# A change to a kernel

A Trainium2 kernel in raw Bass. Each change is traced through the code before it is run; then its result is given, and at the end why.

## The inputs

From the reference program:

~~~python
kernel_name = 'mk_xattn_seq_d1_seqx_r2_e184a8'
~~~

The reference program's inputs, by name, type and shape:

~~~text
x: float32 [2, 2048, 640]
ctx_2048: float32 [2, 154, 1024]
L0_xattn_Wq: float32 [640, 640]
L0_xattn_Wk: float32 [640, 1024]
L0_xattn_Wv: float32 [640, 1024]
L0_xattn_Wk_ip: float32 [640, 1024]
L0_xattn_Wv_ip: float32 [640, 1024]
L0_xattn_Wo: float32 [640, 640]
L0_xattn_bo: float32 [640]
~~~

## The kernel

This version passes the check below. Parts that the changes do not touch are left out, as marked.

~~~python
from contextlib import ExitStack
import numpy as np
import concourse.bass as bass
from concourse import mybir
ACT = mybir.ActivationFunctionType
ALU = mybir.AluOpType
AXIS = mybir.AxisListType
F32 = mybir.dt.float32
F32R = mybir.dt.float32r
P = 128
BATCHES, SEQ, C, CTX_C = 2, 2048, 640, 1024
HEADS, KEYS, BRANCHES = 20, 77, 2
D = C // HEADS
SCALE = float(np.float32(1.0) / np.sqrt(np.float32(D)))
GROUP = P // D
GROUPS = C // P
CTX_CHUNKS = CTX_C // P
N = 256
SUB = N // P
TILES = BATCHES * SEQ // N
STEPS = TILES // BATCHES
UNITS = TILES * GROUPS
BLK = GROUP * KEYS
SHIFT_ROW = 3 * D
STACK = SHIFT_ROW + BRANCHES
PASSES = 3
STEPS_OF_PRODUCT = PASSES * GROUPS
MAXES = SUB * BRANCHES
A_ITEMS = MAXES + 1
SPREAD_LAG = 5
OUT_LAG = 10
HALF = D // 2
WARM_UP = 7
PIECES = [(0, 1), (1, 2), (2, 4), (4, 6), (6, 8)]
DMA = 16
# ... lines 36 to 39 left out
        self.batch, self.g = divmod(c, GROUPS)
        self.slot = c % 2
        self.fixed = isinstance(self.t, int)
    def plus(self, k):
        return Unit(self.t, self.c + k)
    def tile_plus(self, k):
        return Unit(self.t, self.c - self.g + k * GROUPS)
    def number(self, scale=1, plus=0):
        return self.t * (GROUPS * BATCHES * scale) + (self.c * scale + plus)
    def tile(self, scale=1, plus=0):
        return self.t * (BATCHES * scale) + (self.batch * scale + plus)
    def uses_of_slot(self, scale=1):
        return self.t * (GROUPS * BATCHES // 2 * scale) + (self.c // 2 + 1) * scale
    def exists(self):
        return not self.fixed or 0 <= self.t < STEPS
def wait(eng, sem, value):
    if not isinstance(value, int) or value > 0:
        eng.wait_ge(sem, value)
def build(nc, x_d, ctx_d, wq_d, wk_d, wv_d, wo_d, bo_d, out_d):
    with ExitStack() as stack:
        def sbuf(name, shape, dt=F32, scope=stack):
            return scope.enter_context(nc.sbuf_tensor(name, shape, dt))
        def psum(name):
            return stack.enter_context(nc.psum_tensor(name, [P, 512], F32))
        def sem(name):
            return stack.enter_context(nc.semaphore(name))
# ... lines 66 to 70 left out
        wq_lo = sbuf("wq_lo", [P, GROUPS, C], F32R)
        wo_lo = sbuf("wo_lo", [P, GROUPS, C], F32R)
        k_stack = sbuf("k_stack", [P, BRANCHES, HEADS, BATCHES, KEYS], F32R)
        k_diag = sbuf("k_diag", [P, BRANCHES, GROUPS, BATCHES, GROUP, KEYS], F32R)
        v = sbuf("v", [P, BRANCHES, BATCHES, C])
        bo = sbuf("bo", [P, GROUPS])
        ident = sbuf("ident", [P, P])
# ... lines 78 to 84 left out
        q_hi = sbuf("q_hi", [P, 2, N], F32R)
        q_stack = sbuf("q_stack", [P, 2, GROUP, N], F32R)
        row_max = sbuf("row_max", [P, 2, BRANCHES, GROUP, SUB])
# ... lines 88 to 104 left out
        x_ps = psum("x_ps")
        a_ps = [psum("a_ps0"), psum("a_ps1")]
        b_ps = [psum("b_ps0"), psum("b_ps1")]
# ... lines 108 to 114 left out
        wv_loaded = [[sem(f"wv_loaded{br}_{n}") for n in range(len(PIECES))] for br in range(BRANCHES)]
        wq_hi_done, wq_lo_done = sem("wq_hi_done"), sem("wq_lo_done")
        wo_hi_done, wo_lo_done = sem("wo_hi_done"), sem("wo_lo_done")
        zeroed = sem("zeroed")
        consts = sem("consts")
        low_rows_done = sem("low_rows_done")
        shift_done = sem("shift_done")
        rows_picked = sem("rows_picked")
        k_acc = sem("k_acc")
        k_hi_done = sem("k_hi_done")
        k_lo_done = sem("k_lo_done")
        k_copied = [sem(f"k_copied{n}") for n in range(2)]
# ... lines 127 to 134 left out
        q_hi_done = sem("q_hi_done")
        q_top_done = sem("q_top_done")
        q_low_done = sem("q_low_done")
        q_third = [sem(f"q_third{s}") for s in range(2)]
        a_ready, a_drained = sem("a_ready"), sem("a_drained")
        max_in = [sem(f"max_in{s}") for s in range(2)]
        b_ready, b_drained = sem("b_ready"), sem("b_drained")
        pv_ready = sem("pv_ready")
# ... lines 143 to 147 left out
        scaled_done = sem("scaled_done")
        y_done = sem("y_done")
# ... lines 150 to 154 left out
        stored = sem("stored")
        INV_STEPS = 3
        K_ITEMS = BRANCHES * GROUPS
        k_banks = [a_ps, b_ps]
        v_banks = [[pv_ps, sum_ps], b_ps]
        turn_banks = [x_ps, pv_ps, sum_ps]
        def group_cols(g):
            return slice(g // 2 * BATCHES * KEYS, (g // 2 + 1) * BATCHES * KEYS)
        LAST = Unit(STEPS - 1, GROUPS)
        last_out = [x_ps, pv_ps, x_ps, pv_ps, x_ps, *a_ps, *b_ps, q_ps]
        LAST_CHUNKS = [LAST.plus(m) for m in range(-GROUPS, GROUPS)]
        def last_place(c):
            return x_raw[:, c.g, :] if c.number() >= LAST.number() else res[:, c.g, :]
        block = stack.enter_context(nc.Block())
        def stages(emit):
            def pair(t):
                for c in range(GROUPS * BATCHES):
                    emit(Unit(t, c))
            pair(0)
            with emit.engine.Fori(1, STEPS - 1) as t:
                pair(t)
            pair(STEPS - 1)
        @block.sync
        def _(sp):
# ... lines 179 to 192 left out
            pieces(wv_d, 0, wv_loaded, range(4, len(PIECES)))
            sp.dma_start(bo[:], bo_d).then_inc(bo_loaded, DMA)
            sp.wait_ge(k_acc, 2)
            pieces(wv_d, 1, wv_loaded)
            sp.dma_start(wo_raw[:], wo_d).then_inc(wo_loaded, DMA)
            sp.wait_ge(x_lo_done, 1)
            sp.dma_start(x_raw[:], x_d[0, 1]).then_inc(x_loaded, DMA)
            def maxima(u):
                wait(sp, a_drained, u.number(A_ITEMS, A_ITEMS))
                sp.dma_start(q_stack[SHIFT_ROW:STACK, u.slot].bitcast(F32),
                             max_rows[:, u.slot, :].bitcast(F32)).then_inc(max_in[u.slot], DMA)
            def store(c):
                wait(sp, y_added, c.number(1, 1))
                sp.dma_start(out_d[c.t, c.batch, :, c.g, :], res[:, c.g, :]).then_inc(stored, DMA)
            def load_residual(c):
                wait(sp, stored, c.number(DMA, (1 - GROUPS) * DMA))
                if c.fixed and c.number() == 0:
                    sp.wait_ge(v_acc, BRANCHES)
# ... lines 211 to 215 left out
            def emit(u):
                ahead = u.tile_plus(2)
                if u.plus(1).exists():
                    maxima(u.plus(1))
                if u.plus(2).exists():
                    third_block(u.plus(2))
                if u.plus(-OUT_LAG).exists():
                    store(u.plus(-OUT_LAG))
                if u.plus(GROUPS - OUT_LAG).exists():
                    load_residual(u.plus(GROUPS - OUT_LAG))
                if u.g == 2 and ahead.exists():
                    wait(sp, x_lo_done, u.tile(1, 2))
                    sp.dma_start(x_raw[:], x_d[ahead.t, ahead.batch]).then_inc(x_loaded, DMA)
# ... lines 229 to 238 left out
        def _(pool):
            nc.gpsimd.memset(ident[:], 0.0).then_inc(consts, 1)
            pool.wait_ge(consts, 1)
            nc.gpsimd.affine_select(out=ident[:], in_=ident[:], compare_op=ALU.not_equal, fill=1.0, base=0,
                                    pattern=[[-1, P]], channel_multiplier=1).then_inc(consts, 1)
            nc.gpsimd.memset(sum_one[:], 0.0).then_inc(consts, 1)
            nc.gpsimd.memset(sum_first[:], 1.0).then_inc(consts, 1)
            pool.wait_ge(consts, 4)
            nc.gpsimd.memset(sum_one[:, D - 1:2 * D:HALF], 1.0).then_inc(consts, 1)
            for c in (0, HALF):
                nc.gpsimd.memset(sum_first[:, c + 1:c + BRANCHES * GROUPS], 0.0).then_inc(consts, 1)
            nc.gpsimd.memset(k_diag[:, 1].bitcast(F32), 0.0).then_inc(zeroed, 1)
            nc.gpsimd.memset(spread[:].bitcast(F32), 0.0).then_inc(consts, 1)
            for step, row in enumerate((0, HALF)):
                pool.wait_ge(consts, 8 + step)
                nc.gpsimd.affine_select(out=spread[:], in_=spread[:], compare_op=ALU.not_equal, fill=1.0, base=-row,
                                        pattern=[[-1, BRANCHES * GROUPS], [-D, GROUP], [0, D]],
                                        channel_multiplier=1).then_inc(consts, 1)
            def split_x(u):
                wait(pool, x_hi_done, u.tile(1, 1))
                nc.gpsimd.tensor_tensor(x_lo[:, u.batch], x_raw[:], x_hi[:, u.batch].bitcast(F32),
                                        ALU.subtract).then_inc(x_lo_done, 1)
            def add_branches(u):
                wait(pool, scaled_done, u.number(1, 1))
                s = u.slot
                nc.gpsimd.tensor_tensor(scaled[:, s, 0:N], scaled[:, s, 0:N], scaled[:, s, N:2 * N],
                                        ALU.add).then_inc(attn_done, 1)
            def attn_low(u):
                wait(pool, attn_hi_done, u.number(1, 1))
                nc.gpsimd.tensor_tensor(attn_lo[:, u.batch, u.g, :], scaled[:, u.slot, 0:N],
                                        attn_hi[:, u.batch, u.g, :].bitcast(F32), ALU.subtract).then_inc(attn_lo_done, 1)
            def add_residual(c):
                wait(pool, y_done, c.number(1, 1))
                wait(pool, res_loaded[c.g], c.tile(DMA, DMA))
                nc.gpsimd.tensor_tensor(res[:, c.g, :], y[:, c.slot, :], res[:, c.g, :], ALU.add).then_inc(y_added, 1)
            def emit(u):
                ahead, norm, chunk = u.tile_plus(1), u.plus(-1 - SPREAD_LAG), u.plus(-OUT_LAG)
                if norm.exists():
                    add_branches(norm)
                    attn_low(norm)
                if u.g == 1 and ahead.exists() and not (u.fixed and u.number() == 1):
                    split_x(ahead)
                if chunk.exists():
                    add_residual(chunk)
            split_x(Unit(0, 0))
            split_x(Unit(0, GROUPS))
            emit.engine = pool
            stages(emit)
            add_branches(LAST.plus(-1))
            attn_low(LAST.plus(-1))
            add_branches(LAST)
            for g in range(GROUPS):
                if g + 1 < GROUPS:
                    add_branches(LAST.plus(g + 1))
                attn_low(LAST.plus(g))
        @block.scalar
        def _(act):
            def q_high(u):
                wait(act, q_acc, u.number(1, 1))
                wait(act, a_ready, u.number(A_ITEMS, -A_ITEMS))
                wait(act, q_low_done, u.number(1, -1))
                nc.scalar.activation(q_hi[:, u.slot, :], q_ps[:, 0:N], ACT.Copy).then_inc(q_hi_done, 1)
            def q_top(u):
                wait(act, b_ready, u.number(GROUP, -GROUP))
                wait(act, q_hi_done, u.number(1, 1))
                for j in range(GROUP):
                    done = nc.scalar.activation(q_stack[0:D, u.slot, j, :],
                                                q_hi[j * D:(j + 1) * D, u.slot, :].bitcast(F32), ACT.Copy)
                done.then_inc(q_top_done, 1)
            def exp(u, j):
                wait(act, b_ready, u.number(GROUP, j + 1))
                if j == 0:
                    wait(act, pv_ready, u.number())
                nc.scalar.activation(probs[0:KEYS, j, :], b_ps[j % 2][0:KEYS, :], ACT.Exp).then_inc(b_drained, 1)
            def keep_pv(u):
                wait(act, pv_ready, u.number(1, 1))
                wait(act, scaled_done, u.number(1, 1 - SPREAD_LAG))
                nc.scalar.activation(pv_sb[:, u.g, :], pv_ps[:], ACT.Copy).then_inc(pv_drained, 1)
            def split_x(u):
                wait(act, x_loaded, u.tile(DMA, DMA))
                wait(act, q_acc, u.number(1, -GROUPS))
                nc.scalar.activation(x_hi[:, u.batch], x_raw[:], ACT.Copy).then_inc(x_hi_done, 1)
            def keep_sums(u):
                wait(act, pv_ready, u.number(1, GROUPS))
                wait(act, inv_done, u.tile(INV_STEPS))
                nc.scalar.activation(inv[:], sum_ps[:, 0:N], ACT.Copy).then_inc(sums_kept, 1)
            def add_bias(c):
                wait(act, out_ready, c.number(1, 1))
                nc.scalar.activation(y[:, c.slot, :], x_ps[:, 0:N], ACT.Identity, bias=bo[:, c.g:c.g + 1]).then_inc(y_done, 1)
            def attn_high(u):
                wait(act, attn_done, u.number(1, 1))
                nc.scalar.activation(attn_hi[:, u.batch, u.g, :], scaled[:, u.slot, 0:N], ACT.Copy).then_inc(attn_hi_done, 1)
            def emit(u):
                before, ahead, nxt = u.tile_plus(-1), u.tile_plus(2), u.plus(2)
                norm, chunk = u.plus(-1 - SPREAD_LAG), u.plus(-OUT_LAG)
                exp(u, 0)
                exp(u, 1)
                if u.plus(-1).exists():
                    keep_pv(u.plus(-1))
                if u.g == 0 and before.exists():
                    keep_sums(before)
                exp(u, 2)
                if norm.exists():
                    attn_high(norm)
                exp(u, 3)
                if nxt.exists():
                    q_high(nxt)
                    q_top(nxt)
                if chunk.exists():
                    add_bias(chunk)
                if u.g == GROUPS - 1 and ahead.exists():
                    split_x(ahead)
                if u.fixed and u.number() == 0:
                    split_x(Unit(0, GROUPS))
                if u.fixed and u.number() in range(GROUPS):
                    weight_high(wo_hi[:, u.g], wo_raw[:, u.g], wo_loaded, wo_hi_done)
            def weight_high(hi, raw, loaded, done):
                act.wait_ge(loaded, DMA)
                nc.scalar.activation(hi, raw, ACT.Copy).then_inc(done, 1)
            def keys_high(item):
                br, g = divmod(item, GROUPS)
                act.wait_ge(k_acc, br + 1)
                if g >= 2:
                    act.wait_ge(k_lo_done, item - 1)
                for j in range(GROUP):
                    rows = slice(j * D, (j + 1) * D)
                    done = nc.scalar.activation(
                        k_diag[rows, br, g, :, j, :],
                        k_banks[br][g % 2][rows, group_cols(g)].rearrange("p (b n) -> p b n", b=BATCHES),
                        ACT.Copy, scale=SCALE)
                done.then_inc(k_hi_done, 1)
            def keys_top(item):
                br, g = divmod(item, GROUPS)
                act.wait_ge(k_hi_done, item + 1)
                for j in range(GROUP):
                    nc.scalar.activation(k_stack[0:D, br, g * GROUP + j],
                                         k_diag[j * D:(j + 1) * D, br, g, :, j, :].bitcast(F32),
                                         ACT.Copy).then_inc(k_copied[0], 1)
            def keep_v(br):
                act.wait_ge(v_acc, br + 1)
                nc.scalar.activation(v_chan[br][:, 0::2],
                                     v_banks[br][0][:, 0:3 * BATCHES * KEYS].rearrange("p (g n) -> p g n", g=3),
                                     ACT.Copy).then_inc(v_kept[0], 1)
            def place_v(item):
                br, g = divmod(item, GROUPS)
                act.wait_ge(v_turned, item + 1)
                nc.scalar.activation(v[0:KEYS, br, :, g * P:(g + 1) * P],
                                     turn_banks[item % 3][0:KEYS, 0:BATCHES * P].rearrange("p (b c) -> p b c", b=BATCHES),
                                     ACT.Copy).then_inc(v_done[0], 1)
            act.wait_ge(consts, 2)
            act.wait_ge(shift_done, 1)
            for br in range(BRANCHES):
                nc.scalar.activation(k_stack[SHIFT_ROW:STACK, br], k_stack[SHIFT_ROW:STACK, br].bitcast(F32), ACT.Copy,
                                     scale=ident[SHIFT_ROW:STACK, SHIFT_ROW + br:SHIFT_ROW + br + 1]).then_inc(rows_picked, 1)
            act.wait_ge(zeroed, 2)
            text_items, ip_items = range(GROUPS), range(GROUPS, K_ITEMS)
            for item in text_items:
                keys_high(item)
# ... lines 397 to 422 left out
                attn_high(LAST.plus(g))
        @block.vector
        def _(dve):
            nc.vector.memset(k_diag[:, 0].bitcast(F32), 0.0).then_inc(zeroed, 1)
            nc.vector.memset(k_stack[SHIFT_ROW:STACK].bitcast(F32), -1.0).then_inc(shift_done, 1)
            nc.vector.memset(v[64:P], 0.0).then_inc(v_zeroed, 1)
            dve.wait_ge(consts, 2)
            nc.vector.tensor_reduce(low_rows[:], ident[:].rearrange("p (j d) -> p j d", j=GROUP)[:, :, HALF:], AXIS.XY,
                                    ALU.add, negate=True).then_inc(low_rows_done, 1)
            def weight_low(hi, raw, lo, hi_done, count, done):
                dve.wait_ge(hi_done, count)
                nc.vector.tensor_tensor(lo, raw, hi.bitcast(F32), ALU.subtract).then_inc(done, 1)
            def q_low(u):
                wait(dve, q_hi_done, u.number(1, 1))
                wait(dve, b_ready, u.number(GROUP, -GROUP))
                for j in range(GROUP):
                    rows = slice(j * D, (j + 1) * D)
                    done = nc.vector.tensor_tensor(q_stack[D:2 * D, u.slot, j, :], q_ps[rows, 0:N],
                                                   q_hi[rows, u.slot, :].bitcast(F32), ALU.subtract)
                done.then_inc(q_low_done, 1)
            def max_piece(u, k):
                sub, br = divmod(k, BRANCHES)
                wait(dve, a_ready, u.number(A_ITEMS, k + 1))
                bank = a_ps[(u.c * A_ITEMS + k) % 2]
                nc.vector.tensor_reduce(row_max[:, u.slot, br, :, sub],
                                        bank[:, 0:BLK].rearrange("p (j n) -> p j n", j=GROUP), AXIS.X,
                                        ALU.max).then_inc(a_drained, 1)
            def max_turned(u):
                wait(dve, a_ready, u.number(A_ITEMS, A_ITEMS))
                wait(dve, max_in[u.slot], u.uses_of_slot(DMA) - DMA)
                nc.vector.tensor_copy(max_rows[:, u.slot, :],
                                      a_ps[(u.c * A_ITEMS + MAXES) % 2][0:BRANCHES * SUB * GROUP, 0:P]).then_inc(a_drained, 1)
            def invert_sums(u):
                wait(dve, sums_kept, u.tile(1, 1))
                nc.vector.reciprocal(inv[:], inv[:]).then_inc(inv_done, 1)
                wait(dve, inv_spread, u.number())
                wait(dve, inv_done, u.tile(INV_STEPS, 1))
                nc.vector.tensor_copy(inv_hi[:], inv[:]).then_inc(inv_done, 1)
                wait(dve, inv_done, u.tile(INV_STEPS, 2))
                nc.vector.scalar_tensor_tensor(out=inv_parts[:], in0=inv_hi[:].bitcast(F32), scalar=low_rows[:],
                                               in1=inv[:], op0=ALU.mult, op1=ALU.add).then_inc(inv_done, 1)
            def normalise(u, bank=x_ps):
                wait(dve, inv_spread, u.number(1, 1))
                wait(dve, pv_drained, u.number(1, 1))
                wait(dve, attn_lo_done, u.number(1, -1))
                nc.vector.tensor_tensor(scaled[:, u.slot, :], bank[:], pv_sb[:, u.g, :],
                                        ALU.mult).then_inc(scaled_done, 1)
            def finish_last(n):
                c = LAST_CHUNKS[n]
                dve.wait_ge(out_ready, c.number(1, 1))
                if c.number() < LAST.number():
                    dve.wait_ge(res_loaded[c.g], c.tile(DMA, DMA))
                nc.vector.scalar_tensor_tensor(out=last_place(c), in0=last_out[n][:, 0:N], scalar=bo[:, c.g:c.g + 1],
                                               in1=last_place(c), op0=ALU.add, op1=ALU.add).then_inc(last_added, 1)
            def emit(u):
                norm, nxt = u.plus(-1 - SPREAD_LAG), u.plus(1)
                if norm.exists():
                    normalise(norm)
                if nxt.exists():
                    for k in range(MAXES):
                        max_piece(nxt, k)
                    max_turned(nxt)
                if u.g == 0 and u.tile_plus(-1).exists():
                    invert_sums(u.tile_plus(-1))
                if u.plus(2).exists():
                    q_low(u.plus(2))
                if u.fixed and u.number() in range(GROUPS):
                    weight_low(wo_hi[:, u.g], wo_raw[:, u.g], wo_lo[:, u.g], wo_hi_done, u.g + 1, wo_lo_done)
            def keys_low(item):
                br, g = divmod(item, GROUPS)
                dve.wait_ge(k_hi_done, item + 1)
                for j in range(GROUP):
                    rows = slice(j * D, (j + 1) * D)
                    done = nc.vector.scalar_tensor_tensor(
                        out=k_stack[2 * D:3 * D, br, g * GROUP + j],
                        in0=k_banks[br][g % 2][rows, group_cols(g)].rearrange("p (b n) -> p b n", b=BATCHES),
                        scalar=SCALE, in1=k_diag[rows, br, g, :, j, :].bitcast(F32), op0=ALU.mult, op1=ALU.subtract)
                done.then_inc(k_lo_done, 1)
            def keys_second(item):
                br, g = divmod(item, GROUPS)
                for j in range(GROUP):
                    nc.vector.tensor_copy(k_stack[D:2 * D, br, g * GROUP + j],
                                          k_diag[j * D:(j + 1) * D, br, g, :, j, :].bitcast(F32)).then_inc(k_copied[1], 1)
            def keep_v(br):
                dve.wait_ge(v_acc, br + 1)
                nc.vector.tensor_copy(v_chan[br][:, 1::2],
                                      v_banks[br][1][:, 0:2 * BATCHES * KEYS].rearrange("p (g n) -> p g n", g=2)
                                      ).then_inc(v_kept[1], 1)
            def place_v(item):
                br, g = divmod(item, GROUPS)
                dve.wait_ge(v_turned, item + 1)
                nc.vector.tensor_copy(v[0:KEYS, br, :, g * P:(g + 1) * P],
                                      turn_banks[item % 3][0:KEYS, 0:BATCHES * P].rearrange("p (b c) -> p b c", b=BATCHES)
                                      ).then_inc(v_done[1], 1)
# ... lines 517 to 526 left out
            keep_v(0)
            q_low(Unit(0, 0))
            nc.vector.memset(probs[64:P], 0.0).then_inc(probs_zeroed, 1)
            for k in range(MAXES):
                max_piece(Unit(0, 0), k)
            dve.wait_ge(v_zeroed, 1)
            max_turned(Unit(0, 0))
            for item in range(1, GROUPS, 2):
# ... lines 535 to 537 left out
            q_low(Unit(0, 1))
            for item in range(GROUPS + 2, K_ITEMS, 2):
                place_v(item)
            dve.wait_ge(bo_loaded, DMA)
            dve.wait_ge(low_rows_done, 1)
            emit.engine = dve
            stages(emit)
            normalise(LAST.plus(-1))
            invert_sums(LAST)
            finish_last(0)
            normalise(LAST, sum_ps)
# ... lines 549 to 558 left out
        def _(pe):
            LAST_CHUNK = PASSES * (GROUPS - 1)
# ... lines 561 to 564 left out
            def project_q(u, first=0, end=STEPS_OF_PRODUCT):
                if not u.exists():
                    return
                cols = slice(u.g * P, (u.g + 1) * P)
                if first == 0:
                    if u.g == 0:
                        wait(pe, x_lo_done, u.tile(1, 1))
                    wait(pe, q_low_done, u.number())
                for n in range(first, end):
                    done = product_step(n, q_ps[:, 0:N], lambda k: wq_hi[:, k, cols], lambda k: wq_lo[:, k, cols],
                                        lambda k: x_hi[:, u.batch, k, :], lambda k: x_lo[:, u.batch, k, :])
                if end == STEPS_OF_PRODUCT:
                    done.then_inc(q_acc, 1)
            def max_scores(u, k):
                sub, br = divmod(k, BRANCHES)
                if k == 0:
                    wait(pe, q_hi_done, u.number(1, 1))
                wait(pe, a_drained, u.number(A_ITEMS, k - 1))
                nc.tensor.matmul(a_ps[(u.c * A_ITEMS + k) % 2][:, 0:BLK], q_hi[:, u.slot, sub * P:(sub + 1) * P],
                                 k_diag[:, br, u.g, u.batch].rearrange("p j n -> p (j n)"),
                                 start=True, stop=True).then_inc(a_ready, 1)
            def turn_maxima(u):
                wait(pe, a_drained, u.number(A_ITEMS, MAXES))
                nc.tensor.transpose(a_ps[(u.c * A_ITEMS + MAXES) % 2][0:BRANCHES * SUB * GROUP, 0:P],
                                    row_max[:, u.slot].rearrange("p r j s -> p (r j s)"), ident[:]).then_inc(a_ready, 1)
            def scores(u, j):
                if j == 0:
                    wait(pe, q_low_done, u.number(1, 1))
                    wait(pe, q_third[u.slot], u.uses_of_slot(DMA))
                    wait(pe, max_in[u.slot], u.uses_of_slot(DMA))
                wait(pe, b_drained, u.number(GROUP, j - 1))
                for br in range(BRANCHES):
                    done = nc.tensor.matmul(b_ps[j % 2][0:KEYS, br * N:(br + 1) * N],
                                            k_stack[0:STACK, br, u.g * GROUP + j, u.batch, :],
                                            q_stack[0:STACK, u.slot, j, :], start=True, stop=True)
                done.then_inc(b_ready, 1)
            def row_sums(u):
                wait(pe, b_drained, u.number(GROUP, GROUP))
                if u.g == 0:
                    wait(pe, sums_kept, u.tile())
# ... lines 605 to 615 left out
            def weigh_values(u):
                wait(pe, pv_drained, u.number())
                for br in range(BRANCHES):
                    for j in range(GROUP):
                        h = u.g * GROUP + j
                        done = nc.tensor.matmul(pv_ps[j * D:(j + 1) * D, br * N:(br + 1) * N],
                                                v[:, br, u.batch, h * D:(h + 1) * D],
                                                probs[:, j, br * N:(br + 1) * N], start=True, stop=True)
                done.then_inc(pv_ready, 1)
            def spread_matmuls(u, bank):
                for br in range(BRANCHES):
                    sel = spread[:, BRANCHES * u.g + br].rearrange("p j d -> p (j d)")
                    done = nc.tensor.matmul(bank[:, br * N:(br + 1) * N], sel, inv_parts[:], start=True, stop=True)
                done.then_inc(inv_spread, 1)
            def spread_inverse(u):
                if u.g == 0:
                    wait(pe, inv_done, u.tile(INV_STEPS, INV_STEPS))
                wait(pe, scaled_done, u.number())
                wait(pe, y_done, u.number(1, 1 + SPREAD_LAG - OUT_LAG))
                spread_matmuls(u, x_ps)
            def project_out(c):
                wait(pe, scaled_done, c.number(1, OUT_LAG - SPREAD_LAG))
                out_chunk(c, x_ps)
            def out_chunk(c, bank):
                cols = slice(c.g * P, (c.g + 1) * P)
                for n in range(STEPS_OF_PRODUCT):
                    if c.g == 0 and n == 0:
                        wait(pe, attn_hi_done, c.number(1, GROUPS - 1))
                    if c.g == 0 and n == 2 * (GROUPS - 1):
                        wait(pe, attn_lo_done, c.number(1, GROUPS - 1))
                    if c.g == 0 and n == LAST_CHUNK:
                        wait(pe, attn_hi_done, c.number(1, GROUPS))
                    if c.g == 0 and n == STEPS_OF_PRODUCT - 1:
                        wait(pe, attn_lo_done, c.number(1, GROUPS))
                    done = product_step(n, bank[:, 0:N], lambda k: wo_hi[:, k, cols], lambda k: wo_lo[:, k, cols],
                                        lambda k: attn_hi[:, c.batch, k, :], lambda k: attn_lo[:, c.batch, k, :])
                done.then_inc(out_ready, 1)
            def end_last_tiles():
                def spread_last(g):
                    if g == 0:
                        pe.wait_ge(inv_done, LAST.tile(INV_STEPS, INV_STEPS))
# ... lines 657 to 659 left out
                def grow(k):
                    pe.wait_ge(attn_hi_done, LAST.number(1, k + 1))
                    chunks = [(bank[:, 0:N], slice(m * P, (m + 1) * P)) for m, bank in enumerate(last_out[GROUPS:])]
                    for out, cols in chunks:
                        for w in (wo_hi, wo_lo):
                            nc.tensor.matmul(out, w[:, k, cols], attn_hi[:, LAST.batch, k, :],
                                             start=(k == 0 and w is wo_hi), stop=False, skip_group_check=True)
                    pe.wait_ge(attn_lo_done, LAST.number(1, k + 1))
                    for out, cols in chunks:
                        done = nc.tensor.matmul(out, wo_hi[:, k, cols], attn_lo[:, LAST.batch, k, :], start=False,
                                                stop=(k == GROUPS - 1), skip_group_check=True)
                        if k == GROUPS - 1:
                            done.then_inc(out_ready, 1)
                def chunk(n):
                    if n == 0:
                        pe.wait_ge(scaled_done, LAST.number())
                    elif n == 1:
                        pe.wait_ge(pv_drained, UNITS)
                    else:
                        pe.wait_ge(last_added, n - 1)
                    out_chunk(LAST_CHUNKS[n], last_out[n])
# ... lines 681 to 693 left out
                    grow(k)
            def emit(u):
                nxt, norm, chunk = u.plus(1), u.plus(-SPREAD_LAG), u.plus(-OUT_LAG)
                def find_max(k):
                    if nxt.exists():
                        max_scores(nxt, k) if k < MAXES else turn_maxima(nxt)
                find_max(0)
                find_max(1)
                scores(u, 0)
                scores(u, 1)
                project_q(u.plus(2), 0, 8)
                find_max(2)
                scores(u, 2)
                find_max(3)
                project_q(u.plus(2), 8, 10)
                scores(u, 3)
                project_q(u.plus(2), 10, 13)
                find_max(MAXES)
                project_q(u.plus(2), 13)
                if chunk.exists():
                    project_out(chunk)
                row_sums(u)
                weigh_values(u)
                if norm.exists():
                    spread_inverse(norm)
                if u.fixed and u.number() == OUT_LAG - 1:
                    pe.wait_ge(wo_lo_done, GROUPS)
            def project_ctx(banks, weights_loaded, br, chunks, done_sem):
                w = stage[br][:].rearrange("p (k c) -> p k c", k=CTX_CHUNKS)
                for k in chunks:
# ... lines 724 to 733 left out
            def turn_v(item):
                br, g = divmod(item, GROUPS)
                pe.wait_ge(v_kept[g % 2], br + 1)
                if item >= 3:
                    pe.wait_ge(v_done[(item - 3) % 2], (item - 3) // 2 + 1)
                for b in range(BATCHES):
                    done = nc.tensor.transpose(turn_banks[item % 3][0:KEYS, b * P:(b + 1) * P],
                                               v_chan[br][:, g, b * KEYS:(b + 1) * KEYS], ident[:])
                done.then_inc(v_turned, 1)
# ... lines 743 to 751 left out
            def project_ip_values(first_chunk, end):
                project_ctx(v_banks[1], wv_loaded, 1, range(first_chunk, end), v_acc)
            project_ip_values(0, 1)
            pe.wait_ge(wq_lo_done, 1)
            project_q(first)
            project_ip_values(1, 4)
            max_scores(first, 0)
            max_scores(first, 1)
            project_ip_values(4, 5)
            max_scores(first, 2)
            max_scores(first, 3)
            project_ip_values(5, 6)
            turn_maxima(first)
            turn_v(0)
# ... lines 766 to 770 left out
            project_q(first.plus(1))
            for item in range(GROUPS, K_ITEMS):
                turn_v(item)
            for n in range(2):
                pe.wait_ge(k_copied[n], K_ITEMS * GROUP)
            pe.wait_ge(rows_picked, BRANCHES)
            emit.engine = pe
            stages(emit)
            end_last_tiles()
def kernel(x, ctx_2048, L0_xattn_Wq, L0_xattn_Wk, L0_xattn_Wv, L0_xattn_Wk_ip, L0_xattn_Wv_ip, L0_xattn_Wo, L0_xattn_bo):
# ... lines 781 to 797 left out
    args = [nc.dram_tensor(name, a.shape, mybir.dt.from_np(a.dtype), kind="ExternalInput").ap()
            for name, a in arrays.items()]
    out = nc.dram_tensor("y_out", (STEPS, BATCHES, P, GROUPS, N), F32, kind="ExternalOutput").ap()
# ... lines 801 to 804 left out
~~~

## The check

Each version is built for the chip and then run in the instruction-level simulator with its race detector on. The run must end, and the outputs must be finite and agree with the reference within bounds. A version can fail by a data race, a semaphore race, a deadlock, NaN or inf, wrong values, a read of memory that it has not written, or a refusal by the build. The simulator fills memory that was never written with NaN and refuses most reads of bytes that still belong to an earlier tile.

## Change 1, to the kernel above

~~~diff
--- before.py
+++ after.py
@@ -20,13 +20,12 @@
 TILES = BATCHES * SEQ // N
 STEPS = TILES // BATCHES
 UNITS = TILES * GROUPS
-BLK = GROUP * KEYS
+BLK = BRANCHES * KEYS
 SHIFT_ROW = 3 * D
 STACK = SHIFT_ROW + BRANCHES
 PASSES = 3
 STEPS_OF_PRODUCT = PASSES * GROUPS
-MAXES = SUB * BRANCHES
-A_ITEMS = MAXES + 1
+MAX_ITEMS = GROUP + 1
 SPREAD_LAG = 5
 OUT_LAG = 10
 HALF = D // 2
@@ -71,7 +70,7 @@
         wq_lo = sbuf("wq_lo", [P, GROUPS, C], F32R)
         wo_lo = sbuf("wo_lo", [P, GROUPS, C], F32R)
         k_stack = sbuf("k_stack", [P, BRANCHES, HEADS, BATCHES, KEYS], F32R)
-        k_diag = sbuf("k_diag", [P, BRANCHES, GROUPS, BATCHES, GROUP, KEYS], F32R)
+        k_heads = sbuf("k_heads", [P, GROUPS, BATCHES, BRANCHES, KEYS], F32R)
         v = sbuf("v", [P, BRANCHES, BATCHES, C])
         bo = sbuf("bo", [P, GROUPS])
         ident = sbuf("ident", [P, P])
@@ -115,7 +114,6 @@
         wv_loaded = [[sem(f"wv_loaded{br}_{n}") for n in range(len(PIECES))] for br in range(BRANCHES)]
         wq_hi_done, wq_lo_done = sem("wq_hi_done"), sem("wq_lo_done")
         wo_hi_done, wo_lo_done = sem("wo_hi_done"), sem("wo_lo_done")
-        zeroed = sem("zeroed")
         consts = sem("consts")
         low_rows_done = sem("low_rows_done")
         shift_done = sem("shift_done")
@@ -136,7 +134,9 @@
         q_top_done = sem("q_top_done")
         q_low_done = sem("q_low_done")
         q_third = [sem(f"q_third{s}") for s in range(2)]
-        a_ready, a_drained = sem("a_ready"), sem("a_drained")
+        max_ready, max_turned_over = sem("max_ready"), sem("max_turned_over")
+        first_max_ready = sem("first_max_ready")
+        max_read = sem("max_read")
         max_in = [sem(f"max_in{s}") for s in range(2)]
         b_ready, b_drained = sem("b_ready"), sem("b_drained")
         pv_ready = sem("pv_ready")
@@ -155,6 +155,7 @@
         stored = sem("stored")
         INV_STEPS = 3
         K_ITEMS = BRANCHES * GROUPS
+        max_banks = [*b_ps, *a_ps]
         k_banks = [a_ps, b_ps]
         v_banks = [[pv_ps, sum_ps], b_ps]
         turn_banks = [x_ps, pv_ps, sum_ps]
@@ -198,7 +199,7 @@
             sp.wait_ge(x_lo_done, 1)
             sp.dma_start(x_raw[:], x_d[0, 1]).then_inc(x_loaded, DMA)
             def maxima(u):
-                wait(sp, a_drained, u.number(A_ITEMS, A_ITEMS))
+                wait(sp, max_read, u.number(MAX_ITEMS, MAX_ITEMS))
                 sp.dma_start(q_stack[SHIFT_ROW:STACK, u.slot].bitcast(F32),
                              max_rows[:, u.slot, :].bitcast(F32)).then_inc(max_in[u.slot], DMA)
             def store(c):
@@ -247,7 +248,6 @@
             nc.gpsimd.memset(sum_one[:, D - 1:2 * D:HALF], 1.0).then_inc(consts, 1)
             for c in (0, HALF):
                 nc.gpsimd.memset(sum_first[:, c + 1:c + BRANCHES * GROUPS], 0.0).then_inc(consts, 1)
-            nc.gpsimd.memset(k_diag[:, 1].bitcast(F32), 0.0).then_inc(zeroed, 1)
             nc.gpsimd.memset(spread[:].bitcast(F32), 0.0).then_inc(consts, 1)
             for step, row in enumerate((0, HALF)):
                 pool.wait_ge(consts, 8 + step)
@@ -272,10 +272,11 @@
                 wait(pool, res_loaded[c.g], c.tile(DMA, DMA))
                 nc.gpsimd.tensor_tensor(res[:, c.g, :], y[:, c.slot, :], res[:, c.g, :], ALU.add).then_inc(y_added, 1)
             def emit(u):
-                ahead, norm, chunk = u.tile_plus(1), u.plus(-1 - SPREAD_LAG), u.plus(-OUT_LAG)
+                ahead, norm, chunk = u.tile_plus(1), u.plus(-SPREAD_LAG), u.plus(-OUT_LAG)
+                if norm.plus(-1).exists():
+                    attn_low(norm.plus(-1))
                 if norm.exists():
                     add_branches(norm)
-                    attn_low(norm)
                 if u.g == 1 and ahead.exists() and not (u.fixed and u.number() == 1):
                     split_x(ahead)
                 if chunk.exists():
@@ -284,7 +285,6 @@
             split_x(Unit(0, GROUPS))
             emit.engine = pool
             stages(emit)
-            add_branches(LAST.plus(-1))
             attn_low(LAST.plus(-1))
             add_branches(LAST)
             for g in range(GROUPS):
@@ -295,7 +295,7 @@
         def _(act):
             def q_high(u):
                 wait(act, q_acc, u.number(1, 1))
-                wait(act, a_ready, u.number(A_ITEMS, -A_ITEMS))
+                wait(act, max_ready, u.number(1, -1))
                 wait(act, q_low_done, u.number(1, -1))
                 nc.scalar.activation(q_hi[:, u.slot, :], q_ps[:, 0:N], ACT.Copy).then_inc(q_hi_done, 1)
             def q_top(u):
@@ -331,16 +331,14 @@
             def emit(u):
                 before, ahead, nxt = u.tile_plus(-1), u.tile_plus(2), u.plus(2)
                 norm, chunk = u.plus(-1 - SPREAD_LAG), u.plus(-OUT_LAG)
-                exp(u, 0)
-                exp(u, 1)
                 if u.plus(-1).exists():
                     keep_pv(u.plus(-1))
                 if u.g == 0 and before.exists():
                     keep_sums(before)
-                exp(u, 2)
                 if norm.exists():
                     attn_high(norm)
-                exp(u, 3)
+                for j in range(GROUP):
+                    exp(u, j)
                 if nxt.exists():
                     q_high(nxt)
                     q_top(nxt)
@@ -360,19 +358,15 @@
                 act.wait_ge(k_acc, br + 1)
                 if g >= 2:
                     act.wait_ge(k_lo_done, item - 1)
-                for j in range(GROUP):
-                    rows = slice(j * D, (j + 1) * D)
-                    done = nc.scalar.activation(
-                        k_diag[rows, br, g, :, j, :],
-                        k_banks[br][g % 2][rows, group_cols(g)].rearrange("p (b n) -> p b n", b=BATCHES),
-                        ACT.Copy, scale=SCALE)
-                done.then_inc(k_hi_done, 1)
+                nc.scalar.activation(k_heads[:, g, :, br, :],
+                                     k_banks[br][g % 2][:, group_cols(g)].rearrange("p (b n) -> p b n", b=BATCHES),
+                                     ACT.Copy, scale=SCALE).then_inc(k_hi_done, 1)
             def keys_top(item):
                 br, g = divmod(item, GROUPS)
                 act.wait_ge(k_hi_done, item + 1)
                 for j in range(GROUP):
                     nc.scalar.activation(k_stack[0:D, br, g * GROUP + j],
-                                         k_diag[j * D:(j + 1) * D, br, g, :, j, :].bitcast(F32),
+                                         k_heads[j * D:(j + 1) * D, g, :, br, :].bitcast(F32),
                                          ACT.Copy).then_inc(k_copied[0], 1)
             def keep_v(br):
                 act.wait_ge(v_acc, br + 1)
@@ -390,7 +384,6 @@
             for br in range(BRANCHES):
                 nc.scalar.activation(k_stack[SHIFT_ROW:STACK, br], k_stack[SHIFT_ROW:STACK, br].bitcast(F32), ACT.Copy,
                                      scale=ident[SHIFT_ROW:STACK, SHIFT_ROW + br:SHIFT_ROW + br + 1]).then_inc(rows_picked, 1)
-            act.wait_ge(zeroed, 2)
             text_items, ip_items = range(GROUPS), range(GROUPS, K_ITEMS)
             for item in text_items:
                 keys_high(item)
@@ -423,7 +416,6 @@
                 attn_high(LAST.plus(g))
         @block.vector
         def _(dve):
-            nc.vector.memset(k_diag[:, 0].bitcast(F32), 0.0).then_inc(zeroed, 1)
             nc.vector.memset(k_stack[SHIFT_ROW:STACK].bitcast(F32), -1.0).then_inc(shift_done, 1)
             nc.vector.memset(v[64:P], 0.0).then_inc(v_zeroed, 1)
             dve.wait_ge(consts, 2)
@@ -440,18 +432,17 @@
                     done = nc.vector.tensor_tensor(q_stack[D:2 * D, u.slot, j, :], q_ps[rows, 0:N],
                                                    q_hi[rows, u.slot, :].bitcast(F32), ALU.subtract)
                 done.then_inc(q_low_done, 1)
-            def max_piece(u, k):
-                sub, br = divmod(k, BRANCHES)
-                wait(dve, a_ready, u.number(A_ITEMS, k + 1))
-                bank = a_ps[(u.c * A_ITEMS + k) % 2]
-                nc.vector.tensor_reduce(row_max[:, u.slot, br, :, sub],
-                                        bank[:, 0:BLK].rearrange("p (j n) -> p j n", j=GROUP), AXIS.X,
-                                        ALU.max).then_inc(a_drained, 1)
+            def max_piece(u, j, bank):
+                if not (u.fixed and u.number() == 0):
+                    wait(dve, max_ready, u.number(1, 1))
+                nc.vector.tensor_reduce(row_max[:, u.slot, :, j, :].rearrange("p r s -> p s r"),
+                                        bank[:, 0:SUB * BLK].rearrange("p (s r n) -> p s r n", s=SUB, r=BRANCHES),
+                                        AXIS.X, ALU.max).then_inc(max_read, 1)
             def max_turned(u):
-                wait(dve, a_ready, u.number(A_ITEMS, A_ITEMS))
+                wait(dve, max_turned_over, u.number(1, 1))
                 wait(dve, max_in[u.slot], u.uses_of_slot(DMA) - DMA)
                 nc.vector.tensor_copy(max_rows[:, u.slot, :],
-                                      a_ps[(u.c * A_ITEMS + MAXES) % 2][0:BRANCHES * SUB * GROUP, 0:P]).then_inc(a_drained, 1)
+                                      a_ps[0][0:BRANCHES * SUB * GROUP, 0:P]).then_inc(max_read, 1)
             def invert_sums(u):
                 wait(dve, sums_kept, u.tile(1, 1))
                 nc.vector.reciprocal(inv[:], inv[:]).then_inc(inv_done, 1)
@@ -461,7 +452,7 @@
                 wait(dve, inv_done, u.tile(INV_STEPS, 2))
                 nc.vector.scalar_tensor_tensor(out=inv_parts[:], in0=inv_hi[:].bitcast(F32), scalar=low_rows[:],
                                                in1=inv[:], op0=ALU.mult, op1=ALU.add).then_inc(inv_done, 1)
-            def normalise(u, bank=x_ps):
+            def normalise(u, bank=a_ps[1]):
                 wait(dve, inv_spread, u.number(1, 1))
                 wait(dve, pv_drained, u.number(1, 1))
                 wait(dve, attn_lo_done, u.number(1, -1))
@@ -475,15 +466,18 @@
                 nc.vector.scalar_tensor_tensor(out=last_place(c), in0=last_out[n][:, 0:N], scalar=bo[:, c.g:c.g + 1],
                                                in1=last_place(c), op0=ALU.add, op1=ALU.add).then_inc(last_added, 1)
             def emit(u):
-                norm, nxt = u.plus(-1 - SPREAD_LAG), u.plus(1)
-                if norm.exists():
+                norm, nxt = u.plus(-SPREAD_LAG), u.plus(1)
+                if nxt.exists():
+                    if not (u.fixed and u.number() == 0):
+                        for j in range(GROUP):
+                            max_piece(nxt, j, max_banks[j])
+                    max_turned(nxt)
+                if norm.exists() and u.g != 0:
                     normalise(norm)
-                if nxt.exists():
-                    for k in range(MAXES):
-                        max_piece(nxt, k)
-                    max_turned(nxt)
                 if u.g == 0 and u.tile_plus(-1).exists():
                     invert_sums(u.tile_plus(-1))
+                if norm.exists() and u.g == 0:
+                    normalise(norm)
                 if u.plus(2).exists():
                     q_low(u.plus(2))
                 if u.fixed and u.number() in range(GROUPS):
@@ -496,13 +490,13 @@
                     done = nc.vector.scalar_tensor_tensor(
                         out=k_stack[2 * D:3 * D, br, g * GROUP + j],
                         in0=k_banks[br][g % 2][rows, group_cols(g)].rearrange("p (b n) -> p b n", b=BATCHES),
-                        scalar=SCALE, in1=k_diag[rows, br, g, :, j, :].bitcast(F32), op0=ALU.mult, op1=ALU.subtract)
+                        scalar=SCALE, in1=k_heads[rows, g, :, br, :].bitcast(F32), op0=ALU.mult, op1=ALU.subtract)
                 done.then_inc(k_lo_done, 1)
             def keys_second(item):
                 br, g = divmod(item, GROUPS)
                 for j in range(GROUP):
                     nc.vector.tensor_copy(k_stack[D:2 * D, br, g * GROUP + j],
-                                          k_diag[j * D:(j + 1) * D, br, g, :, j, :].bitcast(F32)).then_inc(k_copied[1], 1)
+                                          k_heads[j * D:(j + 1) * D, g, :, br, :].bitcast(F32)).then_inc(k_copied[1], 1)
             def keep_v(br):
                 dve.wait_ge(v_acc, br + 1)
                 nc.vector.tensor_copy(v_chan[br][:, 1::2],
@@ -527,8 +521,9 @@
             keep_v(0)
             q_low(Unit(0, 0))
             nc.vector.memset(probs[64:P], 0.0).then_inc(probs_zeroed, 1)
-            for k in range(MAXES):
-                max_piece(Unit(0, 0), k)
+            for j in range(GROUP):
+                dve.wait_ge(first_max_ready, j // 2 + 1)
+                max_piece(Unit(0, 0), j, a_ps[j % 2])
             dve.wait_ge(v_zeroed, 1)
             max_turned(Unit(0, 0))
             for item in range(1, GROUPS, 2):
@@ -538,11 +533,12 @@
             q_low(Unit(0, 1))
             for item in range(GROUPS + 2, K_ITEMS, 2):
                 place_v(item)
+            for j in range(GROUP):
+                max_piece(Unit(0, 1), j, max_banks[j])
             dve.wait_ge(bo_loaded, DMA)
             dve.wait_ge(low_rows_done, 1)
             emit.engine = dve
             stages(emit)
-            normalise(LAST.plus(-1))
             invert_sums(LAST)
             finish_last(0)
             normalise(LAST, sum_ps)
@@ -575,23 +571,32 @@
                                         lambda k: x_hi[:, u.batch, k, :], lambda k: x_lo[:, u.batch, k, :])
                 if end == STEPS_OF_PRODUCT:
                     done.then_inc(q_acc, 1)
-            def max_scores(u, k):
-                sub, br = divmod(k, BRANCHES)
-                if k == 0:
-                    wait(pe, q_hi_done, u.number(1, 1))
-                wait(pe, a_drained, u.number(A_ITEMS, k - 1))
-                nc.tensor.matmul(a_ps[(u.c * A_ITEMS + k) % 2][:, 0:BLK], q_hi[:, u.slot, sub * P:(sub + 1) * P],
-                                 k_diag[:, br, u.g, u.batch].rearrange("p j n -> p (j n)"),
-                                 start=True, stop=True).then_inc(a_ready, 1)
+            def max_matmuls(u, heads, banks):
+                for sub in range(SUB):
+                    for j, bank in zip(heads, banks):
+                        rows = slice(j * D, (j + 1) * D)
+                        done = nc.tensor.matmul(bank[:, sub * BLK:(sub + 1) * BLK],
+                                                q_hi[rows, u.slot, sub * P:(sub + 1) * P],
+                                                k_heads[rows, u.g, u.batch].rearrange("p r n -> p (r n)"),
+                                                start=True, stop=True, skip_group_check=True)
+                return done
+            def max_scores(u):
+                wait(pe, q_hi_done, u.number(1, 1))
+                wait(pe, max_read, u.number(MAX_ITEMS))
+                wait(pe, scaled_done, u.number(1, -1 - SPREAD_LAG))
+                max_matmuls(u, range(GROUP), max_banks).then_inc(max_ready, 1)
             def turn_maxima(u):
-                wait(pe, a_drained, u.number(A_ITEMS, MAXES))
-                nc.tensor.transpose(a_ps[(u.c * A_ITEMS + MAXES) % 2][0:BRANCHES * SUB * GROUP, 0:P],
-                                    row_max[:, u.slot].rearrange("p r j s -> p (r j s)"), ident[:]).then_inc(a_ready, 1)
+                wait(pe, max_read, u.number(MAX_ITEMS, GROUP))
+                nc.tensor.transpose(a_ps[0][0:BRANCHES * SUB * GROUP, 0:P],
+                                    row_max[:, u.slot].rearrange("p r j s -> p (r j s)"), ident[:]
+                                    ).then_inc(max_turned_over, 1)
             def scores(u, j):
                 if j == 0:
                     wait(pe, q_low_done, u.number(1, 1))
                     wait(pe, q_third[u.slot], u.uses_of_slot(DMA))
                     wait(pe, max_in[u.slot], u.uses_of_slot(DMA))
+                if j < 2 and u.plus(1).exists():
+                    wait(pe, max_read, u.number(MAX_ITEMS, MAX_ITEMS + j + 1))
                 wait(pe, b_drained, u.number(GROUP, j - 1))
                 for br in range(BRANCHES):
                     done = nc.tensor.matmul(b_ps[j % 2][0:KEYS, br * N:(br + 1) * N],
@@ -631,10 +636,10 @@
                 if u.g == 0:
                     wait(pe, inv_done, u.tile(INV_STEPS, INV_STEPS))
                 wait(pe, scaled_done, u.number())
-                wait(pe, y_done, u.number(1, 1 + SPREAD_LAG - OUT_LAG))
-                spread_matmuls(u, x_ps)
+                wait(pe, max_read, u.number(MAX_ITEMS, (SPREAD_LAG + 1) * MAX_ITEMS + GROUP))
+                spread_matmuls(u, a_ps[1])
             def project_out(c):
-                wait(pe, scaled_done, c.number(1, OUT_LAG - SPREAD_LAG))
+                wait(pe, y_done, c.number())
                 out_chunk(c, x_ps)
             def out_chunk(c, bank):
                 cols = slice(c.g * P, (c.g + 1) * P)
@@ -694,28 +699,24 @@
                     grow(k)
             def emit(u):
                 nxt, norm, chunk = u.plus(1), u.plus(-SPREAD_LAG), u.plus(-OUT_LAG)
-                def find_max(k):
-                    if nxt.exists():
-                        max_scores(nxt, k) if k < MAXES else turn_maxima(nxt)
-                find_max(0)
-                find_max(1)
+                project_q(u.plus(2), 0, 5)
                 scores(u, 0)
+                project_q(u.plus(2), 5, 8)
                 scores(u, 1)
-                project_q(u.plus(2), 0, 8)
-                find_max(2)
+                project_q(u.plus(2), 8, 12)
                 scores(u, 2)
-                find_max(3)
-                project_q(u.plus(2), 8, 10)
+                project_q(u.plus(2), 12)
                 scores(u, 3)
-                project_q(u.plus(2), 10, 13)
-                find_max(MAXES)
-                project_q(u.plus(2), 13)
+                if nxt.exists():
+                    turn_maxima(nxt)
+                if norm.exists():
+                    spread_inverse(norm)
                 if chunk.exists():
                     project_out(chunk)
                 row_sums(u)
                 weigh_values(u)
-                if norm.exists():
-                    spread_inverse(norm)
+                if u.plus(2).exists():
+                    max_scores(u.plus(2))
                 if u.fixed and u.number() == OUT_LAG - 1:
                     pe.wait_ge(wo_lo_done, GROUPS)
             def project_ctx(banks, weights_loaded, br, chunks, done_sem):
@@ -755,11 +756,11 @@
             pe.wait_ge(wq_lo_done, 1)
             project_q(first)
             project_ip_values(1, 4)
-            max_scores(first, 0)
-            max_scores(first, 1)
+            wait(pe, q_hi_done, 1)
+            max_matmuls(first, (0, 1), a_ps).then_inc(first_max_ready, 1)
             project_ip_values(4, 5)
-            max_scores(first, 2)
-            max_scores(first, 3)
+            wait(pe, max_read, 2)
+            max_matmuls(first, (2, 3), a_ps).then_inc(first_max_ready, 1)
             project_ip_values(5, 6)
             turn_maxima(first)
             turn_v(0)
@@ -771,6 +772,9 @@
             project_q(first.plus(1))
             for item in range(GROUPS, K_ITEMS):
                 turn_v(item)
+            pe.wait_ge(max_read, MAX_ITEMS)
+            wait(pe, q_hi_done, 2)
+            max_matmuls(first.plus(1), range(GROUP), max_banks).then_inc(max_ready, 2)
             for n in range(2):
                 pe.wait_ge(k_copied[n], K_ITEMS * GROUP)
             pe.wait_ge(rows_picked, BRANCHES)
~~~

### Trace

1. Hunks in order.
- Constants: `BLK` goes from 308 to 154. `MAXES` and `A_ITEMS` go, and `MAX_ITEMS` = 5 arrives.
- `k_diag` becomes `k_heads` [P, g, batch, branch, key]. `zeroed` goes.
- `a_ready`/`a_drained` become `max_ready`, `max_turned_over`, `first_max_ready` and `max_read`. `max_banks` = b_ps0, b_ps1, a_ps0, a_ps1.
- SP `maxima` waits on `max_read`.
- Pool: the `k_diag` memset goes, `add_branches` runs one unit earlier, and a tail call goes.
- ACT: `q_high` waits on `max_ready`; the exps move behind `keep_pv`, `keep_sums` and `attn_high`; `keys_high` is one instruction; the `zeroed` wait goes.
- DVE: new `max_piece` and `max_turned`; `normalise` reads a_ps1 one unit earlier; the preamble gains the pieces of unit 1; a tail call goes.
- PE: `max_matmuls`, `max_scores`, `turn_maxima`, two waits in `scores`, `spread_inverse` into a_ps1, `project_out` waiting on `y_done`, a reordered `emit`, and preamble calls.

2. Shapes. `bank[:, 0:SUB * BLK]` is 308 fp32 columns of a 512-column bank. The input view is [p, s, r, n] and the output view is [p, s, r], so they agree. `row_max` still flattens to 16 columns for the transpose. `k_heads[:, g, :, br, :]` is [128, 2, 77], matching the rearranged bank.

3. Is a K = 32 operand at partitions 32j legal? The Trainium skill's tensor engine page allows row tiles starting at 0, 32, 64 and 96. The skill's PSUM page also requires different row tiles not to share a bank at once. `zip(heads, banks)` gives each head its own bank, and both subs of a head use the same row tile. In the preamble, heads 2 and 3 reuse a_ps only after `wait(pe, max_read, 2)`, so heads 0 and 1 are long finished.

4. Removed zeroing. The old product over 128 rows needed the zero blocks of `k_diag`. The new one reads only `rows` of `k_heads`, and `keys_high` writes all 128 partitions. The `consts` numbering is unaffected, since the removed memset incremented `zeroed`. Where PE waits for the keys before the first use is left out.

5. `max_ready` counts. The preamble does `.then_inc(max_ready, 2)`, covering units 0 and 1; after that unit w leaves w + 1. `q_high(u)` waits for u - 1, which means the matmuls of unit u - 2 have finished with that `q_hi` slot. An increment of 2 on a compute instruction is unusual; the skill's overview says compute semaphores step by 1, so some doubt about the build stays open.

6. `max_read` counts: unit w gives 5w + 1 to 5w + 4 from the pieces and 5w + 5 from `max_turned`. Unit 0 reaches 5, the pieces of unit 1 reach 9 before the loop, and DVE `emit(0)` skips pieces and turns unit 1 for 10. `emit(1)` gives 14, then 15.

7. Banks of `max_scores(u + 2)` in PE `emit(u)`.
- b_ps was read by exps of unit u; `row_sums(u)` waits for `b_drained` 4u + 4 just before.
- a_ps0 was read by `max_turned(u + 1)`; the wait is 5(u + 2), which covers it.
- a_ps1 was read by `normalise(u - 5)`; the wait on `scaled_done` is (u + 2) - 6 = u - 4, exactly that unit.
- In the preamble, `turn_v` for items 5 to 9 waits for both `v_kept` at 2, so b_ps is free.

8. `scores(u, 0)` waits for `max_read` 5u + 6, piece 0 of unit u + 1 having left b_ps0; `scores(u, 1)` waits for 5u + 7. Both are guarded by `u.plus(1).exists()`, so the last unit does not ask for pieces that are never made.

9. Order at a tile edge, u = 10. ACT runs `attn_high(4)` before its exps. That needs `add_branches(4)` in Pool `emit(9)`, `normalise(4)` in DVE `emit(9)` and `spread_inverse(4)` in PE `emit(9)`. All precede. DVE then turns unit 11, inverts the sums of tile 1 and normalises unit 5. PE turns unit 11 before `spread_inverse(5)`. No cycle forms here.

10. `spread_inverse(w)` writes a_ps1, which holds head 3 of unit u + 1 with w = u - 5. Its wait is `u.number(MAX_ITEMS, (SPREAD_LAG + 1) * MAX_ITEMS + GROUP)`, with value 5w + 34. At u = 5, w = 0: 34, and unit 6 pieces end at 34. At u = 40, w = 35: 209 = 5·41 + 4. The protection is right in the middle. Does it survive the end, where unit u + 1 does not exist?

11. Sizes: TILES = 2·2048/256 = 16, STEPS = 8, and `stages` emits t = 0, the loop over 1 to 6, and t = 7, ten units each, numbers 0 to 79. `emit(79)` on PE has norm = 74, t = 7, c = 4, which exists. The call is guarded only by `norm.exists()`. Its value is 7·50 + 20 + 34 = 404.

12. Can `max_read` reach 404? Only `max_piece` and `max_turned` increment it. In DVE `emit(78)` the pieces of unit 79 bring it to 399 and `max_turned` to 400. In `emit(79)`, `nxt` is past STEPS and `if nxt.exists()` skips both. The total is 80·5 = 400. `max_read` is a new name, so unprinted unchanged lines cannot increment it. One trip earlier, w = 73 asks for 399, which is met.

13. Consequence: PE stops in `emit(79)` at `wait(pe, max_read, ...)` before `row_sums(79)` and `weigh_values(79)`. DVE then waits in `normalise(74)` for `inv_spread` 75, Pool in `add_branches(74)` for `scaled_done` 75, and ACT behind the missing output chunk. The replaced wait was on `y_done` at w - 4 and had no dependence on a following unit.

14. Tail calls: DVE and Pool now reach unit 74 inside the loop, so dropping `normalise(LAST.plus(-1))` and `add_branches(LAST.plus(-1))` is consistent. The bodies of the final tiles are partly left out and are never reached by PE.

15. Weighing: the increment of 2 is only a doubt about the build, and no unordered access was found in the printed lines. The wait for 404 against a total of 400 is certain on every schedule. The forecast is a hang at the last unit of the stages.

Verdict before the run: it deadlocks (chance of passing: 3 in 100).

### Result

The version deadlocked.

~~~text
DeadlockException: Deadlock detected!
simulate(): machine quiescent with 44 timeline(s) still parked — deadlock:
  core 0 I-1819: parked on SemWait { wait: SyncWait { sync_type: semaphore, id: 176, ant_name: Some("out_ready"), wait_mode: sem_ge_imm, wait_value: Some(70), wait_reg: None }, receive_overhead_ns: 8 }
  core 0 I-2711: parked on SemWait { wait: SyncWait { sync_type: semaphore, id: 175, ant_name: Some("inv_spread"), wait_mode: sem_ge_imm, wait_value: Some(75), wait_reg: None }, receive_overhead_ns: 11 }
  core 0 I-478: parked on SemWait { wait: SyncWait { sync_type: semaphore, id: 179, ant_name: Some("y_added"), wait_mode: sem_ge_imm, wait_value: Some(70), wait_reg: None }, receive_overhead_ns: 0 }
  core 0 I-5624: parked on SemWait { wait: SyncWait { sync_type: semaphore, id: 166, ant_name: Some("max_read"), wait_mode: sem_ge_imm, wait_value: Some(404), wait_reg: None }, receive_overhead_ns: 29 }
[cut]
~~~

## Trying a fix

Steps 10 to 13 found it: I-5624 is PE's wait in `spread_inverse(74)` for `max_read` 404, against 400; the 75, 70 and 70 belong to its dependants. Guard the absent unit. Separately, `chunk(0)` overwrites `x_ps` without waiting for `add_bias(69)`: its old, indirect `y_done` wait was removed.

~~~diff
--- before.py
+++ after.py
@@ -637,5 +637,6 @@
                     wait(pe, inv_done, u.tile(INV_STEPS, INV_STEPS))
                 wait(pe, scaled_done, u.number())
-                wait(pe, max_read, u.number(MAX_ITEMS, (SPREAD_LAG + 1) * MAX_ITEMS + GROUP))
+                if u.plus(SPREAD_LAG + 1).exists():
+                    wait(pe, max_read, u.number(MAX_ITEMS, (SPREAD_LAG + 1) * MAX_ITEMS + GROUP))
                 spread_matmuls(u, a_ps[1])
             def project_out(c):
@@ -679,4 +680,5 @@
                     if n == 0:
                         pe.wait_ge(scaled_done, LAST.number())
+                        pe.wait_ge(y_done, LAST_CHUNKS[0].number())
                     elif n == 1:
                         pe.wait_ge(pv_drained, UNITS)
~~~

Only unit 74 loses the wait. Its remaining `scaled_done` wait for 74 means `normalise(73)` has finished, after the last pieces on DVE, so a_ps1 is free. `chunk(0)` waits for `y_done` 70, which `add_bias(69)` supplies after PE has issued that chunk, so no cycle arises. The main risk is the left-out tail, never reached before, especially its remaining `normalise` calls and banks. Chance of passing: 84 in 100.

The patched version passed the check.

The run confirms that PE now gets past unit 74 and that the left-out tail completes, though the patched version was not run on a chip. The guard cures the hang. The `y_done` hunk was not tested alone, so its need rests on the printed lines. The lines that call `chunk(0)` are left out, and a wait in them could already order it after `add_bias(69)`. The `scaled_done` wait for 75 kept in `chunk(0)` no longer guards `x_ps`, and may order more than needed.

## Why change 1 failed

The deciding rule comes from the code: a wait must not exceed the total of the increments. Before the change, `spread_inverse` waited on `y_done`, which earlier chunks feed, so the last unit could always meet it. That wait also kept `x_ps` safe until `add_bias` of chunk 69 had read it. A bank's next writer has to wait for its last reader. A chip would hang too, because its semaphore would also stop at 400. That is not run.

The trace in hindsight. The forecast of a hang was right. Steps 11 and 12 decided it, and both hold.

Step 5's doubt is settled for the build: `.then_inc(max_ready, 2)` stands in the patched version, which passed.

Step 14 closed early on the tail. The printed `pe.wait_ge(scaled_done, LAST.number())` asks for 75, which guarded `x_ps` while `normalise` read it. After the change `add_bias` of chunk 69 is the last reader, and that is `y_done` 70. The first `attn_hi_done` wait of `chunk(0)`, 74, does not cover it, since ACT runs `attn_high` of unit 73 before that `add_bias`. From the printed lines a race there is likely behind the deadlock; no run showed it, because none had the guard without the added wait.

To carry over. When a wait is moved to a counter fed by a later unit, compute its value for the last unit that calls it and compare that with the counter's final total. When a bank changes readers, recheck the waits in the tail that guarded the old reader.
